# Prologue rework: start-up loads split over two DMA queues, first-batch normalisation shared between ScalarE and VectorE, earlier variance matmul, finer waits before the first t group

A Trainium2 kernel in raw Bass, reviewed for correctness before it was run.

## The reference

~~~python
import numpy as np
import jax
import jax.numpy as jnp
def _softmax(x, axis=-1):
    return jax.nn.softmax(x, axis=axis)
def _gelu(x):
    return jax.nn.gelu(x, approximate=True)
def _silu(x):
    return jax.nn.silu(x)
def _sigmoid(x):
    return jax.nn.sigmoid(x)
def _layernorm(x, axis=-1, eps=1e-5):
    m = jnp.mean(x, axis=axis, keepdims=True)
    v = jnp.var(x, axis=axis, keepdims=True)
    return (x - m) / jnp.sqrt(v + eps)
def _scatter_add(tgt, idx, src, axis=0):
    return tgt.at[idx].add(src)
def _segment_sum(src, seg, n):
    return jax.ops.segment_sum(src, seg, n)
kernel_name = 'mk_conv_seq_d1_conv_nchw512_3166ad'
def setup_inputs(seed: int = 0):
    np.random.seed(seed)
    _w = jnp.asarray
    def _rec_inputs():
        import jax
        import jax.numpy as jnp
        _gk = jax.random.key(seed)
        x = 7.22e-05 + 1 * jax.random.normal(jax.random.fold_in(_gk, 1), (16, 512, 32, 32), jnp.float32)
        return x
    x = _rec_inputs()
    def _L0_conv_setup():
        import jax, jax.numpy as jnp
        import numpy as np
        import math
        C = 512
        G = 32
        EPS = 1e-05
        def _group_norm(x, gamma, beta):
            b, c, h, w = x.shape
            xg = x.reshape(b, G, c // G * h * w)
            mu = jnp.mean(xg, axis=-1, keepdims=True)
            var = jnp.var(xg, axis=-1, keepdims=True)
            xn = ((xg - mu) / jnp.sqrt(var + EPS)).reshape(b, c, h, w)
            return xn * gamma[None, :, None, None] + beta[None, :, None, None]
        key = jax.random.key(seed)
        ks = jax.random.split(key, 7)
        B, H, W = (16, 32, 32)
        x = jax.random.normal(ks[0], (B, C, H, W), dtype=jnp.float32)
        gamma = jnp.ones((C,), dtype=jnp.float32)
        beta = jnp.zeros((C,), dtype=jnp.float32)
        fan = 1.0 / math.sqrt(C)
        qkv_w = jax.random.uniform(ks[1], (3 * C, C), minval=-fan, maxval=fan, dtype=jnp.float32)
        qkv_b = jax.random.uniform(ks[2], (3 * C,), minval=-fan, maxval=fan, dtype=jnp.float32)
        proj_w = jax.random.uniform(ks[3], (C, C), minval=-fan, maxval=fan, dtype=jnp.float32)
        proj_b = jax.random.uniform(ks[4], (C,), minval=-fan, maxval=fan, dtype=jnp.float32)
        return {'x': x, 'gamma': gamma, 'beta': beta, 'qkv_w': qkv_w, 'qkv_b': qkv_b, 'proj_w': proj_w, 'proj_b': proj_b}
    _L0_conv_all = _L0_conv_setup()
    _L0_conv_in = {k: v for k, v in _L0_conv_all.items() if k in ('gamma', 'beta', 'qkv_w', 'qkv_b', 'proj_w', 'proj_b', )}
    del _L0_conv_all
    return {
        "x": x,
        "L0_conv_gamma": _L0_conv_in["gamma"],
        "L0_conv_beta": _L0_conv_in["beta"],
        "L0_conv_qkv_w": _L0_conv_in["qkv_w"],
        "L0_conv_qkv_b": _L0_conv_in["qkv_b"],
        "L0_conv_proj_w": _L0_conv_in["proj_w"],
        "L0_conv_proj_b": _L0_conv_in["proj_b"],
    }
def reference(x, L0_conv_gamma, L0_conv_beta, L0_conv_qkv_w, L0_conv_qkv_b, L0_conv_proj_w, L0_conv_proj_b):
    import jax
    import jax.numpy as jnp
    def _L0_conv_ref(x, gamma, beta, qkv_w, qkv_b, proj_w, proj_b):
        import jax, jax.numpy as jnp
        import numpy as np
        import math
        C = 512
        G = 32
        EPS = 1e-05
        def _group_norm(x, gamma, beta):
            b, c, h, w = x.shape
            xg = x.reshape(b, G, c // G * h * w)
            mu = jnp.mean(xg, axis=-1, keepdims=True)
            var = jnp.var(xg, axis=-1, keepdims=True)
            xn = ((xg - mu) / jnp.sqrt(var + EPS)).reshape(b, c, h, w)
            return xn * gamma[None, :, None, None] + beta[None, :, None, None]
        b, c, h, w = x.shape
        hn = _group_norm(x, gamma, beta)
        qkv = jnp.einsum('bchw,oc->bohw', hn, qkv_w) + qkv_b[None, :, None, None]
        q, k, v = jnp.split(qkv, 3, axis=1)
        q = q.reshape(b, c, h * w).transpose(0, 2, 1)
        k = k.reshape(b, c, h * w).transpose(0, 2, 1)
        v = v.reshape(b, c, h * w).transpose(0, 2, 1)
        scale = 1.0 / math.sqrt(c)
        attn = jax.nn.softmax(jnp.einsum('bnc,bmc->bnm', q, k) * scale, axis=-1)
        out = jnp.einsum('bnm,bmc->bnc', attn, v)
        out = out.transpose(0, 2, 1).reshape(b, c, h, w)
        out = jnp.einsum('bchw,oc->bohw', out, proj_w) + proj_b[None, :, None, None]
        return x + out
    def _gn(v, G=32, eps=1e-5):
        B_, C_, H_, W_ = v.shape
        g = v.reshape(B_, G, C_ // G, H_, W_)
        m = jnp.mean(g, axis=(2, 3, 4), keepdims=True)
        s = jnp.var(g, axis=(2, 3, 4), keepdims=True)
        return ((g - m) / jnp.sqrt(s + eps)).reshape(v.shape)
    def _ln_c(v, eps=1e-6):
        m = jnp.mean(v, axis=1, keepdims=True)
        s = jnp.var(v, axis=1, keepdims=True)
        return (v - m) / jnp.sqrt(s + eps)
    def _ln_t(v, eps=1e-5):
        m = jnp.mean(v, axis=-1, keepdims=True)
        s = jnp.var(v, axis=-1, keepdims=True)
        return (v - m) / jnp.sqrt(s + eps)
    def _to_tokens(v):
        B_, C_, H_, W_ = v.shape
        return v.reshape(B_, C_, H_ * W_).transpose(0, 2, 1)
    def _from_tokens(t, like):
        B_, C_, H_, W_ = like.shape
        return t.transpose(0, 2, 1).reshape(B_, C_, H_, W_)
    x = _L0_conv_ref(x, L0_conv_gamma, L0_conv_beta, L0_conv_qkv_w, L0_conv_qkv_b, L0_conv_proj_w, L0_conv_proj_b)
    return x
_drawn_inputs = setup_inputs
def setup_inputs(seed=0):
    import zlib
    import numpy as np
    out = dict(_drawn_inputs(seed))
    spreads = {'L0_conv_gamma': (1.0, 0.6), 'L0_conv_beta': (0.0, 0.1)}
    factors = {'L0_conv_qkv_b': 3.791}
    for name, (base, spread) in spreads.items():
        noise = np.random.default_rng([zlib.crc32(name.encode()), seed]).standard_normal(out[name].shape)
        drawn = base * np.exp(spread * noise) if base else spread * noise
        out[name] = jnp.asarray(drawn.astype(out[name].dtype))
    for name, factor in factors.items():
        out[name] = (out[name] * factor).astype(out[name].dtype)
    return out
~~~

## The kernel before

This version passed the check below.

Parts that the change does not touch are left out, as marked.

~~~python
import math
from contextlib import ExitStack
import concourse.bass as bass
from concourse import mybir
def attention_block_kernel(nc, x, gamma, beta, qkv_w, qkv_b, proj_w, proj_b, out):
    fp32, fp16, i32 = mybir.dt.float32, mybir.dt.float16, mybir.dt.int32
    ALU, ACT, AX = mybir.AluOpType, mybir.ActivationFunctionType, mybir.AxisListType
    P = 128
    NB, C, HH, WW = x.shape
    N = HH * WW
    GROUP = C // 32
    EPS = 1e-5
    CT, MT = C // P, N // P
    H = 512
    NH = N // H
    KC = 2
    NK = MT // KC
    Q = 32
    SCALE = 1.0 / math.sqrt(C)
    XMAX = 128.0
    W_TOP = 2.0 ** 14
    T_TOP = 2.0 ** 15
    MAXES = 9
    SUMS = 10
    NEWTON = 4
    STATS = 9 + 3 * NEWTON
    U_SCALE = T_TOP / (C * XMAX * W_TOP)
    P_LOG = 11 * math.log(2.0)
    MB = 5
    BATCH = ([("s", i) for i in range(NH * MT)] + [("t", i) for i in range(CT * NH)]
             + [("o", i) for i in range(NH * CT)] + [("u", i) for i in range(MT)])
    LAST = [g for g in BATCH if g[0] in "so"]
    PROLOGUE = [g for g in BATCH if g[0] in "tu"]
    PER = {"s": NH * MT, "t": CT * NH, "o": NH * CT, "u": MT}
    assert len(BATCH) % MB == 0
    BASE = len(PROLOGUE) % MB
    x_d = x.rearrange("b (t p) h w -> b p t (h w)", p=P)
    out_d = out.rearrange("b (t p) h w -> b p t (h w)", p=P)
    ctx = ExitStack()
    with ctx:
        def sb(name, shape, dt=fp32):
            return ctx.enter_context(nc.sbuf_tensor(name, shape, dt))
        def pb(name):
            return ctx.enter_context(nc.psum_tensor(name, [P, 512], fp32))
        def sem(name):
            return ctx.enter_context(nc.semaphore(name))
        xs = [sb(f"x{p}", [P, CT, N]) for p in range(2)]
        xh = [sb(f"xh{p}", [P, CT, N], fp16) for p in range(2)]
        xl = [sb(f"xl{p}", [P, CT, N], fp16) for p in range(2)]
        xf = sb("xf", [P, 2, N])
        th = sb("th", [P, CT, N], fp16)
        tl = sb("tl", [P, CT, N], fp16)
        tf = sb("tf", [P, 4, H])
        uh = sb("uh", [P, MT, C], fp16)
        ul = sb("ul", [P, MT, C], fp16)
        sp = [sb(f"sp{h}", [P, MT, H]) for h in range(NH)]
        pf = sb("pf", [P, 2, KC, H])
        ah = sb("ah", [P, CT, C], fp16)
        al = sb("al", [P, CT, C], fp16)
        bh = sb("bh", [P, CT, C], fp16)
        bl = sb("bl", [P, CT, C], fp16)
# ... lines 62 to 136 left out
        stat_step, stat_pe = sem("stat_step"), sem("stat_pe")
        rs_ready, xf_done, xh_done, xl_done = sem("rs_ready"), sem("xf_done"), sem("xh_done"), sem("xl_done")
        g_step, g_ready = sem("g_step"), sem("g_ready")
        tf_done, tl_done, uh_done = sem("tf_done"), sem("tl_done"), sem("uh_done")
# ... lines 141 to 143 left out
        out_ready, stored, stored_last = sem("out_ready"), sem("stored"), sem("stored_last")
        def count(per, batch, off):
            reg, c = batch
            return per * c + off if reg is None else reg * per + (per * c + off)
        def wait(eng, s, per, batch, off):
            reg, c = batch
            if reg is None:
                if per * c + off > 0:
                    eng.wait_ge(s, per * c + off)
            else:
                assert per * (c + 1) + off > 0
                eng.wait_ge(s, count(per, batch, off))
        def parity(batch):
            reg, c = batch
            return c % 2 if reg is None else (c + 1) % 2
        def nxt(batch):
            return batch[0], batch[1] + 1
        def chunk(h, k):
            v = sp[h][:, KC * k:KC * k + KC, :].bitcast(fp16).rearrange("p a n -> p (a n)")
            return v[:, 0:KC * H], v[:, KC * H:2 * KC * H]
        def batches(eng, one):
            one((None, 0), False)
            with eng.Fori(1, NB - 2, 2) as r:
                one((r, 0), False)
                one((r, 1), False)
            one((None, NB - 1), True)
        block = ctx.enter_context(nc.Block())
        @block.sync
        def _(sp_eng):
            wv = qkv_w.rearrange("(s t p) c -> s p t c", s=3, p=P)
            sp_eng.dma_start(w_qkv[0], wv[0]).then_inc(wqk_in, 16)
            sp_eng.dma_start(w_qkv[1], wv[1]).then_inc(wqk_in, 16)
            sp_eng.dma_start(xs[0][:, :, :], x_d[0]).then_inc(x_in[0], 16)
            sp_eng.dma_start(w_p, proj_w.rearrange("(t p) c -> p t c", p=P)).then_inc(wp_in, 16)
            sp_eng.dma_start(w_qkv[2], wv[2]).then_inc(wv_in, 16)
            def one(b, last):
                if not last:
                    nxt_b = nxt(b)
                    if b[0] is None and b[1] == 0:
                        sp_eng.wait_ge(scratch_free, 1)
                    wait(sp_eng, out_ready, PER["o"], b, 0)
                    src = x_d[1] if b[0] is None else x_d[b[0] + nxt_b[1]]
                    sp_eng.dma_start(xs[parity(nxt_b)][:, :, :], src).then_inc(x_in[parity(nxt_b)], 16)
                for h in range(NH):
                    dst = out_d[b[1]] if b[0] is None else out_d[b[0] + b[1]]
                    if last and h == NH - 1:
                        for c in range(CT):
                            wait(sp_eng, out_ready, PER["o"], b, CT * h + c + 1)
                            sp_eng.dma_start(dst[:, c, h * H:(h + 1) * H], ob[:, c, :]).then_inc(stored_last, 16)
                    else:
                        wait(sp_eng, out_ready, PER["o"], b, CT * (h + 1))
                        sp_eng.dma_start(dst[:, :, h * H:(h + 1) * H], ob[:, :, :]).then_inc(stored, 16)
            batches(sp_eng, one)
            sp_eng.wait_ge(stored, 16 * (NH * NB - 1))
            sp_eng.wait_ge(stored_last, 16 * CT)
        @block.gpsimd
        def _(pool):
# ... lines 201 to 204 left out
            pool.wait_ge(masks, 2)
            nc.gpsimd.affine_select(out=ident[:, :], in_=ident[:, :], compare_op=ALU.not_equal, fill=1.0,
                                    base=0, pattern=[[-1, P]], channel_multiplier=1).then_inc(consts, 1)
            blocks = gmean[:, :].rearrange("p (g j) -> p g j", j=GROUP)
            nc.gpsimd.affine_select(out=blocks, in_=blocks, compare_op=ALU.is_ge, fill=0.0, base=0,
                                    pattern=[[-GROUP, P // GROUP], [0, GROUP]], channel_multiplier=1).then_inc(masks, 1)
            pool.wait_ge(masks, 3)
            nc.gpsimd.affine_select(out=blocks, in_=blocks, compare_op=ALU.is_ge, fill=0.0, base=GROUP - 1,
                                    pattern=[[GROUP, P // GROUP], [0, GROUP]], channel_multiplier=-1).then_inc(consts, 1)
            pool.wait_ge(am_ready, 1)
            nc.gpsimd.partition_all_reduce(amr[:, :], am[:, :], P, bass.bass_isa.ReduceOp.absmax).then_inc(absmax, 1)
            pool.wait_ge(bm_ready, 1)
            nc.gpsimd.partition_all_reduce(bmr[:, :], bm[:, :], P, bass.bass_isa.ReduceOp.absmax).then_inc(bsmax, 1)
        @block.scalar
        def _(act):
            act.dma_start(beta_row, beta.partition_broadcast(P)).then_inc(beta_in, 16)
            with nc.allow_non_contiguous_dma(reason="biases, a value per partition"):
                act.dma_start(qkvb[:, :], qkv_b.rearrange("(t p) -> p t", p=P)).then_inc(beta_in, 16)
                act.dma_start(gam[:, :], gamma.rearrange("(t p) -> p t", p=P)).then_inc(gamma_in, 16)
                act.dma_start(gam_row, gamma.partition_broadcast(P)).then_inc(gamma_in, 16)
                act.dma_start(projb[:, :], proj_b.rearrange("(t p) -> p t", p=P)).then_inc(projb_in, 16)
            def x_norm(bn, c):
                p = parity(bn)
                wait(act, rs_ready, 1, bn, 1)
                wait(act, xl_done, CT, bn, c - 1)
                nc.scalar.activation(xf[:, c % 2, :], xs[p][:, c, :], ACT.Identity,
                                     bias=nb[:, c:c + 1], scale=rs[:, c:c + 1]).then_inc(xf_done, 1)
                nc.scalar.activation(xh[p][:, c, :], xs[p][:, c, :], ACT.Identity,
                                     bias=nb[:, c:c + 1], scale=rs[:, c:c + 1]).then_inc(xh_done, 1)
            def t_group(bn, i, bk):
                ct, mh = i // NH, i % NH
                wait(act, full["t"], PER["t"], bn, i + 1)
                wait(act, tl_done, PER["t"], bn, i - 3)
                nc.scalar.activation(tf[:, i % 4, :], bk[:, :], ACT.Identity,
                                     bias=ta[:, ct:ct + 1], scale=ft[:, 0:1]).then_inc(tf_done, 1)
                nc.scalar.activation(th[:, ct, mh * H:(mh + 1) * H], bk[:, :], ACT.Identity,
                                     bias=ta[:, ct:ct + 1], scale=ft[:, 0:1]).then_inc(evac["t"], 1)
            def u_group(bn, i, bk):
                wait(act, full["u"], PER["u"], bn, i + 1)
                nc.scalar.activation(uh[:, i, :], bk[:, :], ACT.Copy, scale=U_SCALE).then_inc(uh_done, 1)
            def s_group(b, i, bk):
                h, mt = i // MT, i % MT
                wait(act, full["s"], PER["s"], b, i + 1)
                if i == 0:
                    wait(act, g_ready, 1, b, 1)
                if mt == 0:
                    wait(act, full["o"], PER["o"], b, CT * (h + 1) - PER["o"])
                nc.scalar.activation(sp[h][:, mt, :], bk[:, :], ACT.Identity,
                                     bias=gcol[:, mt:mt + 1]).then_inc(evac["s"], 1)
            def exps(b, h, k):
                n = NK * h + k
                wait(act, sub_done, NH * NK, b, n + 1)
                wait(act, sum_step, NH * SUMS, b, SUMS * h + (1 if k >= 2 else k + 2 - SUMS))
                nc.scalar.activation(pf[:, k % 2, :, :], sp[h][:, KC * k:KC * k + KC, :], ACT.Exp,
                                     bias=ebias[:, 0:1], scale=esc[:, 0:1]).then_inc(pf_done, 1)
            def high(b, h, k):
                wait(act, pf_done, NH * NK, b, NK * h + k + 1)
                hi, _ = chunk(h, k)
                nc.scalar.activation(hi, pf[:, k % 2, :, :].rearrange("p a n -> p (a n)"), ACT.Copy).then_inc(ph_done, 1)
            b0 = (None, 0)
            act.wait_ge(consts, 4)
            act.wait_ge(gamma_in, 32)
            for t in range(CT):
                act.wait_ge(set_full, CT + t + 1)
                nc.scalar.activation(w_pt[:, t, :], bank[(CT + t) % MB][:, :], ACT.Copy).then_inc(wpt_read, 1)
            act.wait_ge(a_scale, 1)
            nc.scalar.activation(ah[:, :, :], at32, ACT.Copy, scale=sc[:, 0:1]).then_inc(ah_done, 1)
            for c in range(CT):
                x_norm(b0, c)
            for t in range(CT):
                act.wait_ge(set_full, 2 * CT + t + 1)
                nc.scalar.activation(bt32[:, t, :], bank[(2 * CT + t) % MB][:, :], ACT.Copy,
                                     scale=gam[:, t:t + 1]).then_inc(bt_read, 1)
            act.wait_ge(ta_ready, 1)
            for i in range(CT):
                t_group(b0, i, bank[i % MB])
            act.wait_ge(b_scale, 1)
            nc.scalar.activation(bh[:, :, :], bt32, ACT.Copy, scale=sc[:, 2:3]).then_inc(bh_done, 1)
            for i in range(CT, PER["t"]):
                t_group(b0, i, bank[i % MB])
            for i in range(PER["u"]):
                u_group(b0, i, bank[(PER["t"] + i) % MB])
            def one(b, last):
                bn = nxt(b)
                seq = LAST if last else BATCH
                bk = {g: bank[(BASE + n) % MB] for n, g in enumerate(seq)}
                for i in range(MT):
# ... lines 292 to 294 left out
                for step in s1_order:
# ... lines 296 to 298 left out
                    elif step[0] == "X":
                        x_norm(bn, n)
                    else:
                        (exps if step[0] == "E" else high)(b, 0, n)
# ... lines 303 to 314 left out
        def _(dve):
            v = nc.vector
            steps = [0]
            def link(ins):
                steps[0] += 1
                ins.then_inc(set_step, 1)
                dve.wait_ge(set_step, steps[0])
            def stats(bn, i):
                p = parity(bn)
                if i == 0:
                    wait(dve, x_in[p], 8, bn, 16 - 8 * p)
                ins = v.bn_stats(st[:, i // 2, i % 2, :], xs[p][:, i // 2, (i % 2) * 512:(i % 2 + 1) * 512])
                if i == 2 * CT - 1:
# ... lines 328 to 332 left out
            def norm_b(bn):
# ... lines 334 to 337 left out
                wait(dve, stat_step, STATS, bn, 4)
                v.tensor_tensor(var[:, :], dev[:, :], dev[:, :], ALU.mult).then_inc(stat_step, 1)
                wait(dve, stat_step, STATS, bn, 5)
                v.tensor_tensor(dev[:, :], var[:, :], mv[:, :, 1], ALU.add).then_inc(stat_step, 1)
            def norm_c(bn):
                wait(dve, stat_pe, 2, bn, 2)
                v.tensor_scalar(var[:, :], ps_small[:, CT:2 * CT], EPS, None, ALU.add).then_inc(stat_step, 1)
                wait(dve, stat_step, STATS, bn, 7)
                v.tensor_single_scalar(nt[:, :].bitcast(i32), var[:, :].bitcast(i32), 1,
                                       ALU.logical_shift_right).then_inc(stat_step, 1)
                wait(dve, stat_step, STATS, bn, 8)
                v.tensor_scalar(rs[:, :].bitcast(i32), nt[:, :].bitcast(i32), -1.0, float(0x5F3759DF),
                                ALU.mult, ALU.add).then_inc(stat_step, 1)
                for k in range(NEWTON):
                    wait(dve, stat_step, STATS, bn, 9 + 3 * k)
                    v.tensor_tensor(nt[:, :], rs[:, :], rs[:, :], ALU.mult).then_inc(stat_step, 1)
                    wait(dve, stat_step, STATS, bn, 10 + 3 * k)
                    v.scalar_tensor_tensor(out=dev[:, :], in0=nt[:, :], scalar=-0.5, in1=var[:, :],
                                           op0=ALU.mult, op1=ALU.mult).then_inc(stat_step, 1)
                    wait(dve, stat_step, STATS, bn, 11 + 3 * k)
                    v.scalar_tensor_tensor(out=rs[:, :], in0=dev[:, :], scalar=1.5, in1=rs[:, :],
                                           op0=ALU.add, op1=ALU.mult).then_inc(stat_step, 1)
                wait(dve, stat_step, STATS, bn, STATS)
                v.scalar_tensor_tensor(out=nb[:, :], in0=mg[:, :], scalar=-1.0, in1=rs[:, :],
                                       op0=ALU.mult, op1=ALU.mult).then_inc(rs_ready, 1)
            def x_low(bn, c):
                p = parity(bn)
                wait(dve, xf_done, CT, bn, c + 1)
                wait(dve, xh_done, CT, bn, c + 1)
                v.tensor_tensor(xl[p][:, c, :], xf[:, c % 2, :], xh[p][:, c, :], ALU.subtract).then_inc(xl_done, 1)
            G = 11
            def g_columns(bn):
                x_b = xs[parity(bn)]
                v.tensor_tensor(gr[:, :], gw[:, :], rs[:, :], ALU.mult).then_inc(g_step, 1)
                v.tensor_tensor(gn[:, :], gw[:, :], nb[:, :], ALU.mult).then_inc(g_step, 1)
                wait(dve, g_step, G, bn, 2)
                v.tensor_reduce(g0[:, :], gn[:, :], axis=AX.X, op=ALU.add).then_inc(g_step, 1)
                wait(dve, g_step, G, bn, 3)
                v.tensor_scalar(gacc[:, :], x_b[:, 0, :], gr[:, 0:1], g0[:, 0:1], ALU.mult, ALU.add).then_inc(g_step, 1)
                for c in range(1, CT):
                    wait(dve, g_step, G, bn, 3 + c)
                    v.scalar_tensor_tensor(out=gacc[:, :], in0=x_b[:, c, :], scalar=gr[:, c:c + 1],
                                           in1=gacc[:, :], op0=ALU.mult, op1=ALU.add).then_inc(g_step, 1)
                flat = mx[:, :, :].rearrange("p a n -> p (a n)")
                wait(dve, g_step, G, bn, 7)
                v.transpose(flat, gacc[:, :]).then_inc(g_step, 1)
                wait(dve, g_step, G, bn, 8)
                v.tensor_reduce(gq[:, :], flat.rearrange("p (k i) -> p k i", i=Q), axis=AX.X,
                                op=ALU.add).then_inc(g_step, 1)
                wait(dve, g_step, G, bn, 9)
                for a in range(P // Q):
# ... lines 389 to 392 left out
                v.tensor_reduce(gs[:, :], gg[:, :, :].rearrange("p q m -> p m q"), axis=AX.X,
                                op=ALU.add).then_inc(g_step, 1)
                wait(dve, g_step, G, bn, 11)
                v.tensor_scalar(gcol[:, :], gs[:, :], gc[:, 0:1], None, ALU.add).then_inc(g_ready, 1)
            def t_low(bn, i):
                ct, mh = i // NH, i % NH
# ... lines 399 to 402 left out
            def u_low(bn, i, bk):
                wait(dve, uh_done, PER["u"], bn, i + 1)
                v.scalar_tensor_tensor(out=ul[:, i, :], in0=bk[:, :], scalar=U_SCALE, in1=uh[:, i, :],
                                       op0=ALU.mult, op1=ALU.subtract).then_inc(evac["u"], 1)
            def max_part(b, h, k):
                if k == 0:
# ... lines 409 to 415 left out
            def max_pair(b, h):
                wait(dve, max_step, NH * MAXES, b, MAXES * h + 3)
                v.tensor_tensor(mx[:, 0, :], mx[:, 0, :], mx[:, 1, :], ALU.max).then_inc(max_step, 1)
            def across(src, dst, op, b, step, per, c, done, invert=False):
                wait(dve, step, per, b, c)
                v.transpose(tr[:, :], src).then_inc(step, 1)
                wait(dve, step, per, b, c + 1)
                v.tensor_reduce(rq[:, :], tr[:, :].rearrange("p (k i) -> p k i", i=Q), axis=AX.X, op=op).then_inc(step, 1)
                wait(dve, step, per, b, c + 2)
                for q in range(P // Q):
                    ins = v.tensor_copy(rg[:, q, :], rq[Q * q:Q * q + Q, :])
                ins.then_inc(step, 1)
                wait(dve, step, per, b, c + 3)
                v.tensor_reduce(r1[:, :], rg[:, :, :].rearrange("p q k -> p k q"), axis=AX.X, op=op).then_inc(step, 1)
                wait(dve, step, per, b, c + 4)
                if invert:
                    v.reciprocal(r1[:, :], r1[:, :]).then_inc(step, 1)
                    c += 1
                    wait(dve, step, per, b, c + 4)
                for q in range(P // Q):
                    ins = v.tensor_copy(mb[Q * q:Q * q + Q, :], r1[:, :])
                ins.then_inc(step, 1)
                wait(dve, step, per, b, c + 5)
                v.transpose(dst.rearrange("p (k i) -> p k i", i=Q),
                            mb[:, :].unsqueeze(2).to_broadcast([P, H // Q, Q])).then_inc(done, 1)
# ... lines 441 to 448 left out
            def split(b, h, k):
# ... lines 450 to 453 left out
                if k == 1:
                    v.tensor_tensor(ps2[:, :, :], pf[:, 0, :, :], pf[:, 1, :, :], ALU.add).then_inc(sum_step, 1)
                elif k >= 2:
                    wait(dve, sum_step, a, b, c + k - 1)
                    v.tensor_tensor(ps2[:, :, :], ps2[:, :, :], pf[:, k % 2, :, :], ALU.add).then_inc(sum_step, 1)
            def inverse(b, h):
                wait(dve, sum_step, NH * SUMS, b, SUMS * h + 3)
                v.tensor_tensor(ps2[:, 0, :], ps2[:, 0, :], ps2[:, 1, :], ALU.add).then_inc(sum_step, 1)
                across(ps2[:, 0, :], rinv[h][:, :], ALU.add, b, sum_step, NH * SUMS, SUMS * h + 4, rinv_done, invert=True)
            def out_group(b, i, bk):
                h, c = i // CT, i % CT
                wait(dve, full["o"], PER["o"], b, i + 1)
                if c == 0:
                    wait(dve, rinv_done, NH, b, h + 1)
                    wait(dve, stored, 16 * NH, b, 16 * h)
                v.scalar_tensor_tensor(out=ob[:, c, :], in0=bk[:, :], scalar=cu[:, 0:1], in1=rinv[h][:, :],
                                       op0=ALU.mult, op1=ALU.mult).then_inc(evac["o"], 1)
                wait(dve, evac["o"], PER["o"], b, i + 1)
                v.scalar_tensor_tensor(out=ob[:, c, :], in0=ob[:, c, :], scalar=obias[:, c:c + 1],
                                       in1=xs[parity(b)][:, c, h * H:(h + 1) * H],
                                       op0=ALU.add, op1=ALU.add).then_inc(out_ready, 1)
            b0 = (None, 0)
            def bias_dots(s):
# ... lines 477 to 490 left out
            def powers(dst, src, top):
                link(v.reciprocal(s1[:, dst], src))
                link(v.tensor_scalar(s0[:, dst], s1[:, dst], top, None, ALU.mult))
                link(v.tensor_single_scalar(sc[:, dst].bitcast(i32), s0[:, dst].bitcast(i32), 0x7F800000, ALU.bitwise_and))
                link(v.reciprocal(si[:, dst], sc[:, dst]))
            dve.wait_ge(beta_in, 32)
            dve.wait_ge(wqk_in, 32)
            bias_dots(1)
            tile_sums(vec[:, 0, :], w_qkv[0], 1, vec_ready)
            dve.wait_ge(gamma_in, 32)
            for t in range(CT):
                dve.wait_ge(set_full, t + 1)
                v.scalar_tensor_tensor(out=at32[:, t, :], in0=bank[t % MB][:, :], scalar=gam[:, t:t + 1],
                                       in1=gam_row, op0=ALU.mult, op1=ALU.mult).then_inc(at_read, 1)
                dve.wait_ge(at_read, t + 1)
                link(v.tensor_reduce(tmax[:, t:t + 1], at32[:, t, :], axis=AX.X, op=ALU.max, apply_absolute_value=True))
                if t in (1, 2):
                    for i in range((t - 1) * CT, t * CT):
                        stats(b0, i)
            dve.wait_ge(stat_step, 1)
            norm_a(b0)
            dve.wait_ge(vec_full, 1)
            link(v.tensor_tensor(ta[:, :], ps_va[:, 0:CT], gam[:, :], ALU.mult))
            link(v.tensor_reduce(am[:, 0:1], tmax[:, :], axis=AX.X, op=ALU.max))
            v.tensor_reduce(am[:, 1:2], ta[:, :], axis=AX.X, op=ALU.max, apply_absolute_value=True).then_inc(am_ready, 1)
            norm_b(b0)
            dve.wait_ge(absmax, 1)
            link(v.tensor_scalar(s0[:, 0:1], amr[:, 0:1], 1e-30, None, ALU.max))
            powers(slice(0, 1), s0[:, 0:1], W_TOP)
            link(v.tensor_scalar(s1[:, 2:3], amr[:, 0:1], 1e-30, None, ALU.max))
            link(v.scalar_tensor_tensor(out=s0[:, 1:2], in0=s1[:, 2:3], scalar=C * XMAX, in1=amr[:, 1:2],
                                        op0=ALU.mult, op1=ALU.add))
            powers(slice(1, 2), s0[:, 1:2], T_TOP)
            v.tensor_tensor(ft[:, :], sc[:, 1:2], si[:, 0:1], ALU.mult).then_inc(a_scale, 1)
            norm_c(b0)
            dve.wait_ge(ah_done, 1)
            v.scalar_tensor_tensor(out=al[:, :, :], in0=at32, scalar=sc[:, 0:1], in1=ah[:, :, :],
                                   op0=ALU.mult, op1=ALU.subtract).then_inc(a_split, 1)
            for c in range(CT):
                x_low(b0, c)
            link(v.tensor_scalar(esc[:, :], si[:, 1:2], SCALE, None, ALU.mult))
            v.tensor_scalar(ta[:, :], ta[:, :], sc[:, 1:2], None, ALU.mult).then_inc(ta_ready, 1)
            dve.wait_ge(wv_in, 16)
            bias_dots(2)
            tile_sums(vec_o, w_pt, 2, vo_ready)
            dve.wait_ge(bt_read, CT)
            v.tensor_reduce(bm[:, :], bt32, axis=AX.XY, op=ALU.max, apply_absolute_value=True).then_inc(bm_ready, 1)
            t_low(b0, 0)
            t_low(b0, 1)
            dve.wait_ge(bsmax, 1)
            link(v.tensor_scalar(s0[:, 2:3], bmr[:, :], 1e-30, None, ALU.max))
            powers(slice(2, 3), s0[:, 2:3], W_TOP)
            v.tensor_scalar(cu[:, :], si[:, 2:3], 1.0 / U_SCALE, None, ALU.mult).then_inc(b_scale, 1)
            t_low(b0, 2)
            t_low(b0, 3)
            dve.wait_ge(bh_done, 1)
            v.scalar_tensor_tensor(out=bl[:, :, :], in0=bt32, scalar=sc[:, 2:3], in1=bh[:, :, :],
                                   op0=ALU.mult, op1=ALU.subtract).then_inc(scratch_free, 1)
            bias_dots(0)
            t_low(b0, 4)
            tile_sums(vec[:, 1, :], w_qkv[1], 0, vo_ready)
            link(v.tensor_tensor(prod[:, :], bt[:, 0:CT], bt[:, CT:2 * CT], ALU.mult))
            v.tensor_reduce(prod1[:, :], prod[:, :], axis=AX.X, op=ALU.add).then_inc(vo_ready, 1)
            for i in range(5, PER["t"]):
                t_low(b0, i)
            dve.wait_ge(projb_in, 16)
            dve.wait_ge(vo_full, 1)
            link(v.tensor_tensor(obias[:, :], ps_vb[:, 0:CT], projb[:, :], ALU.add))
            link(v.tensor_tensor(gw[:, :], ps_vb[:, CT:2 * CT], gam[:, :], ALU.mult))
            link(v.tensor_scalar(gw[:, :], gw[:, :], sc[:, 1:2], None, ALU.mult))
            link(v.tensor_scalar(gc[:, :], ps_vb[:, 2 * CT:2 * CT + 1], sc[:, 1:2], None, ALU.mult))
            for i in range(4):
                u_low(b0, i, bank[(PER["t"] + i) % MB])
            g_columns(b0)
            for i in range(4, PER["u"]):
                u_low(b0, i, bank[(PER["t"] + i) % MB])
            def one(b, last):
                bn = nxt(b)
# ... lines 569 to 627 left out
                if not last:
                    g_columns(bn)
                    for i in range(PER["u"]):
                        u_low(bn, i, bk["u", i])
            batches(dve, one)
        @block.tensor
        def _(pe):
            mm = nc.tensor.matmul
            def three(dst, parts, n):
                for k in range(n):
                    (wh, wl), (mh, ml) = parts(k)
                    mm(dst, wh, mh, start=(k == 0), stop=False)
                    mm(dst, wh, ml, start=False, stop=False)
                    ins = mm(dst, wl, mh, start=False, stop=(k == n - 1))
                return ins
            def t_group(bn, i, dst):
                ct, mh = i // NH, i % NH
                p = parity(bn)
                if i == 0:
                    wait(pe, xl_done, CT, bn, CT)
                w, m = slice(ct * P, ct * P + P), slice(mh * H, mh * H + H)
                three(dst[:, :], lambda k: ((ah[:, k, w], al[:, k, w]), (xh[p][:, k, m], xl[p][:, k, m])),
                      CT).then_inc(full["t"], 1)
            def u_group(bn, i, dst):
                p = parity(bn)
                w = slice(i * P, i * P + P)
                three(dst[:, :], lambda k: ((xh[p][:, k, w], xl[p][:, k, w]), (bh[:, k, :], bl[:, k, :])),
                      CT).then_inc(full["u"], 1)
            def s_group(b, i, dst):
                h, mt = i // MT, i % MT
                p = parity(b)
                if i == 0:
                    wait(pe, tl_done, PER["t"], b, PER["t"])
                w, n = slice(mt * P, mt * P + P), slice(h * H, h * H + H)
                three(dst[:, :], lambda k: ((th[:, k, w], tl[:, k, w]), (xh[p][:, k, n], xl[p][:, k, n])),
                      CT).then_inc(full["s"], 1)
            def o_group(b, i, dst):
                h, c = i // CT, i % CT
                w = slice(c * P, c * P + P)
                if i == 0:
                    wait(pe, evac["u"], PER["u"], b, PER["u"])
                for mt in range(MT):
                    hi, lo = chunk(h, mt // KC)
                    n = slice((mt % KC) * H, (mt % KC) * H + H)
                    if c == 0 and mt % KC == 0:
                        wait(pe, pl_done, NH * NK, b, NK * h + mt // KC + 1)
                    mm(dst[:, :], uh[:, mt, w], hi[:, n], start=(mt == 0), stop=False)
                    mm(dst[:, :], uh[:, mt, w], lo[:, n], start=False, stop=False)
                    ins = mm(dst[:, :], ul[:, mt, w], hi[:, n], start=False, stop=(mt == MT - 1))
                ins.then_inc(full["o"], 1)
            def group_means(bn):
                wait(pe, stat_step, STATS, bn, 2)
                mm(ps_small[:, 0:CT], gmean[:, :], mv[:, :, 0], start=True, stop=True).then_inc(stat_pe, 1)
            def group_vars(bn):
                wait(pe, stat_step, STATS, bn, 6)
                mm(ps_small[:, CT:2 * CT], gmean[:, :], dev[:, :], start=True, stop=True).then_inc(stat_pe, 1)
            b0 = (None, 0)
            pe.wait_ge(consts, 4)
            pe.wait_ge(wqk_in, 32)
            wq, wk, wv = w_qkv
            for t in range(CT):
                for o in range(CT):
                    ins = mm(bank[t][:, :], wk[:, o, t * P:t * P + P], wq[:, o, :], start=(o == 0), stop=(o == CT - 1))
                ins.then_inc(set_full, 1)
            pe.wait_ge(vec_ready, 1)
            for t in range(CT):
                ins = mm(ps_va[:, t:t + 1], vec[:, 0, t * P:t * P + P], ones[:, 0:1], start=True, stop=True)
            ins.then_inc(vec_full, 1)
            pe.wait_ge(wp_in, 16)
            for t in range(CT):
                g = CT + t
                if g >= MB:
                    pe.wait_ge(at_read, g - MB + 1)
                for o in range(CT):
                    ins = nc.tensor.transpose(bank[g % MB][:, o * P:o * P + P], w_p[:, o, t * P:t * P + P], ident[:, :])
                ins.then_inc(set_full, 1)
            group_means(b0)
            pe.wait_ge(wv_in, 16)
            pe.wait_ge(wpt_read, CT)
            pe.wait_ge(at_read, CT)
            for t in range(CT):
                for o in range(CT):
                    ins = mm(bank[(2 * CT + t) % MB][:, :], wv[:, o, t * P:t * P + P], w_pt[:, o, :],
                             start=(o == 0), stop=(o == CT - 1))
                ins.then_inc(set_full, 1)
                if t == 0:
                    group_vars(b0)
            pe.wait_ge(a_split, 1)
            pe.wait_ge(bt_read, CT)
            for g, (kind, i) in enumerate(PROLOGUE):
                if g >= MB:
                    k, j = PROLOGUE[g - MB]
                    pe.wait_ge(evac[k], j + 1)
                if (kind, i) == ("u", 0):
                    pe.wait_ge(vo_ready, 3)
                    for t in range(CT):
                        mm(ps_vb[:, t:t + 1], vec_o[:, t * P:t * P + P], ones[:, 0:1], start=True, stop=True)
                        mm(ps_vb[:, CT + t:CT + t + 1], vec[:, 1, t * P:t * P + P], ones[:, 0:1], start=True, stop=True)
                    mm(ps_vb[:, 2 * CT:2 * CT + 1], ones[:, :], prod1[:, :], start=True, stop=True).then_inc(vo_full, 1)
                    pe.wait_ge(scratch_free, 1)
                (t_group if kind == "t" else u_group)(b0, i, bank[g % MB])
            def one(b, last):
                bn = nxt(b)
                seq = LAST if last else BATCH
                for n, (kind, i) in enumerate(seq):
                    if n >= MB:
                        k, j = seq[n - MB]
                        if k in "so":
                            wait(pe, evac[k], PER[k], b, j + 1)
                        else:
                            wait(pe, evac[k], PER[k], bn, j + 1)
                    else:
                        k, j = BATCH[n - MB]
                        wait(pe, evac[k], PER[k], b, j + 1)
                    dst = bank[(BASE + n) % MB]
                    if kind == "s":
# ... lines 744 to 746 left out
                        if i == 6 and not last:
                            group_vars(bn)
                    elif kind == "t":
                        t_group(bn, i, dst)
# ... lines 751 to 755 left out
_INS = ["x", "L0_conv_gamma", "L0_conv_beta", "L0_conv_qkv_w", "L0_conv_qkv_b", "L0_conv_proj_w", "L0_conv_proj_b"]
def kernel(**inputs):
# ... lines 758 to 763 left out
    for name in _INS:
        a = _np.ascontiguousarray(inputs[name])
        arrays[f"in_{name}"] = a
        args.append(nc.dram_tensor(f"in_{name}", a.shape, _mybir.dt.from_np(a.dtype), kind="ExternalInput").ap())
    shape = arrays["in_x"].shape
    args.append(nc.dram_tensor("out_0", shape, _mybir.dt.float32, kind="ExternalOutput").ap())
# ... lines 770 to 773 left out
~~~

## The change

The change shortens the start-up path before the first batch's t groups. The loads of x, `proj_w` and the value weights move to the ACT queue beside the q and k weights on the SP queue. For batch 0, VectorE computes the fp32 normalised tile `xf` while ScalarE computes only the fp16 half `xh`, so neither stalls on the other's slot turnover. The variance matmul is issued two matmuls into the first value-weight group, `esc` and `ta` are scaled earlier, and the first t group waits for each channel tile of `xl` as it needs it.

~~~diff
--- before.py
+++ after.py
@@ -34,8 +34,9 @@
     PER = {"s": NH * MT, "t": CT * NH, "o": NH * CT, "u": MT}
     assert len(BATCH) % MB == 0
     BASE = len(PROLOGUE) % MB
     x_d = x.rearrange("b (t p) h w -> b p t (h w)", p=P)
+    w_parts = qkv_w.rearrange("(s t p) c -> s p t c", s=3, p=P)
     out_d = out.rearrange("b (t p) h w -> b p t (h w)", p=P)
     ctx = ExitStack()
     with ctx:
         def sb(name, shape, dt=fp32):
@@ -169,14 +170,12 @@
             one((None, NB - 1), True)
         block = ctx.enter_context(nc.Block())
         @block.sync
         def _(sp_eng):
-            wv = qkv_w.rearrange("(s t p) c -> s p t c", s=3, p=P)
-            sp_eng.dma_start(w_qkv[0], wv[0]).then_inc(wqk_in, 16)
-            sp_eng.dma_start(w_qkv[1], wv[1]).then_inc(wqk_in, 16)
-            sp_eng.dma_start(xs[0][:, :, :], x_d[0]).then_inc(x_in[0], 16)
-            sp_eng.dma_start(w_p, proj_w.rearrange("(t p) c -> p t c", p=P)).then_inc(wp_in, 16)
-            sp_eng.dma_start(w_qkv[2], wv[2]).then_inc(wv_in, 16)
+            with nc.allow_non_contiguous_dma(reason="gamma, a value per partition"):
+                sp_eng.dma_start(gam[:, :], gamma.rearrange("(t p) -> p t", p=P)).then_inc(gamma_in, 16)
+            sp_eng.dma_start(w_qkv[0], w_parts[0]).then_inc(wqk_in, 16)
+            sp_eng.dma_start(w_qkv[1], w_parts[1]).then_inc(wqk_in, 16)
             def one(b, last):
                 if not last:
                     nxt_b = nxt(b)
                     if b[0] is None and b[1] == 0:
@@ -219,10 +218,12 @@
         def _(act):
             act.dma_start(beta_row, beta.partition_broadcast(P)).then_inc(beta_in, 16)
             with nc.allow_non_contiguous_dma(reason="biases, a value per partition"):
                 act.dma_start(qkvb[:, :], qkv_b.rearrange("(t p) -> p t", p=P)).then_inc(beta_in, 16)
-                act.dma_start(gam[:, :], gamma.rearrange("(t p) -> p t", p=P)).then_inc(gamma_in, 16)
                 act.dma_start(gam_row, gamma.partition_broadcast(P)).then_inc(gamma_in, 16)
+                act.dma_start(xs[0][:, :, :], x_d[0]).then_inc(x_in[0], 16)
+                act.dma_start(w_p, proj_w.rearrange("(t p) c -> p t c", p=P)).then_inc(wp_in, 16)
+                act.dma_start(w_qkv[2], w_parts[2]).then_inc(wv_in, 16)
                 act.dma_start(projb[:, :], proj_b.rearrange("(t p) -> p t", p=P)).then_inc(projb_in, 16)
             def x_norm(bn, c):
                 p = parity(bn)
                 wait(act, rs_ready, 1, bn, 1)
@@ -268,10 +269,12 @@
                 act.wait_ge(set_full, CT + t + 1)
                 nc.scalar.activation(w_pt[:, t, :], bank[(CT + t) % MB][:, :], ACT.Copy).then_inc(wpt_read, 1)
             act.wait_ge(a_scale, 1)
             nc.scalar.activation(ah[:, :, :], at32, ACT.Copy, scale=sc[:, 0:1]).then_inc(ah_done, 1)
+            act.wait_ge(rs_ready, 1)
             for c in range(CT):
-                x_norm(b0, c)
+                nc.scalar.activation(xh[0][:, c, :], xs[0][:, c, :], ACT.Identity,
+                                     bias=nb[:, c:c + 1], scale=rs[:, c:c + 1]).then_inc(xh_done, 1)
             for t in range(CT):
                 act.wait_ge(set_full, 2 * CT + t + 1)
                 nc.scalar.activation(bt32[:, t, :], bank[(2 * CT + t) % MB][:, :], ACT.Copy,
                                      scale=gam[:, t:t + 1]).then_inc(bt_read, 1)
@@ -521,16 +524,20 @@
             link(v.scalar_tensor_tensor(out=s0[:, 1:2], in0=s1[:, 2:3], scalar=C * XMAX, in1=amr[:, 1:2],
                                         op0=ALU.mult, op1=ALU.add))
             powers(slice(1, 2), s0[:, 1:2], T_TOP)
             v.tensor_tensor(ft[:, :], sc[:, 1:2], si[:, 0:1], ALU.mult).then_inc(a_scale, 1)
+            v.tensor_scalar(esc[:, :], si[:, 1:2], SCALE, None, ALU.mult)
+            v.tensor_scalar(ta[:, :], ta[:, :], sc[:, 1:2], None, ALU.mult).then_inc(ta_ready, 1)
             norm_c(b0)
             dve.wait_ge(ah_done, 1)
             v.scalar_tensor_tensor(out=al[:, :, :], in0=at32, scalar=sc[:, 0:1], in1=ah[:, :, :],
                                    op0=ALU.mult, op1=ALU.subtract).then_inc(a_split, 1)
             for c in range(CT):
+                if c >= 1:
+                    dve.wait_ge(xl_done, c)
+                v.tensor_scalar(xf[:, c % 2, :], xs[0][:, c, :], rs[:, c:c + 1], nb[:, c:c + 1],
+                                ALU.mult, ALU.add).then_inc(xf_done, 1)
                 x_low(b0, c)
-            link(v.tensor_scalar(esc[:, :], si[:, 1:2], SCALE, None, ALU.mult))
-            v.tensor_scalar(ta[:, :], ta[:, :], sc[:, 1:2], None, ALU.mult).then_inc(ta_ready, 1)
             dve.wait_ge(wv_in, 16)
             bias_dots(2)
             tile_sums(vec_o, w_pt, 2, vo_ready)
             dve.wait_ge(bt_read, CT)
@@ -642,13 +649,14 @@
                 return ins
             def t_group(bn, i, dst):
                 ct, mh = i // NH, i % NH
                 p = parity(bn)
-                if i == 0:
-                    wait(pe, xl_done, CT, bn, CT)
                 w, m = slice(ct * P, ct * P + P), slice(mh * H, mh * H + H)
-                three(dst[:, :], lambda k: ((ah[:, k, w], al[:, k, w]), (xh[p][:, k, m], xl[p][:, k, m])),
-                      CT).then_inc(full["t"], 1)
+                def parts(k):
+                    if i == 0:
+                        wait(pe, xl_done, CT, bn, k + 1)
+                    return (ah[:, k, w], al[:, k, w]), (xh[p][:, k, m], xl[p][:, k, m])
+                three(dst[:, :], parts, CT).then_inc(full["t"], 1)
             def u_group(bn, i, dst):
                 p = parity(bn)
                 w = slice(i * P, i * P + P)
                 three(dst[:, :], lambda k: ((xh[p][:, k, w], xl[p][:, k, w]), (bh[:, k, :], bl[:, k, :])),
@@ -708,11 +716,11 @@
             for t in range(CT):
                 for o in range(CT):
                     ins = mm(bank[(2 * CT + t) % MB][:, :], wv[:, o, t * P:t * P + P], w_pt[:, o, :],
                              start=(o == 0), stop=(o == CT - 1))
+                    if (t, o) == (0, 1):
+                        group_vars(b0)
                 ins.then_inc(set_full, 1)
-                if t == 0:
-                    group_vars(b0)
             pe.wait_ge(a_split, 1)
             pe.wait_ge(bt_read, CT)
             for g, (kind, i) in enumerate(PROLOGUE):
                 if g >= MB:
~~~

## The check

The check is the build for the chip, then a run in the instruction-level simulator with its race detector on. The run must end, and the outputs must be finite and agree with the reference within bounds. The ways it can end:

A. it passes
B. a data race: two accesses to the same memory (SBUF, PSUM or DRAM) that nothing orders, a PSUM bank conflict among them
C. a semaphore race: a wait that different increments can meet, or an increment or clear that is not ordered with a wait and can change what the wait sees
D. deadlock or hang: instructions wait on each other for ever, whether the build finds the cycle, the simulator stops, or the run times out
E. NaN or inf turns up in an output or on the way
F. wrong values: finite, but they differ from the reference by more than the check allows
G. a read of memory that was never written or still holds another tile's data, or an access out of bounds
H. the build refuses the kernel: no space, an operand or instruction that the hardware rules do not allow, or a check of the builder such as low-precision accumulation
I. the chip stops the program with an error

## The review, before the run

**Least trusted: `nb` on VectorE, batch 0.** `norm_c(b0)` ends with the write of `nb`, signalled by `.then_inc(rs_ready, 1)`. Its last wait, `stat_step` at `STATS` = 21, covers `rs` but not `nb`.

VectorE then runs `dve.wait_ge(ah_done, 1)`, the `al` subtraction, and for c = 0 the new `v.tensor_scalar(xf[:, c % 2, :], xs[0][:, c, :], rs[:, c:c + 1], nb[:, c:c + 1], ...)`. The only wait inside the loop is under `if c >= 1`, so c = 0 has none.

- `ah_done` does not help. ScalarE increments it after `a_scale` and before its own `act.wait_ge(rs_ready, 1)`, so it says nothing about `nb`.
- `x_low(b0, 0)` waits on `xh_done`, which does follow `rs_ready`, but only after the `tensor_scalar` has been issued.
- In the old code ScalarE was the first reader of `nb` and waited on `rs_ready`. The later VectorE reader, `g_columns`, was covered through `xh_done`. The new reader has no such path.

Every other visible same-engine read-after-write in this kernel has a wait, for example `link`, the `stat_step` chain, `evac["o"]` before `ob` is read again, and ScalarE's own `pf_done` in `high`. The Trainium skill's VectorE page states that the drain does not make a same-engine read-after-write safe, a `[P,1]` scalar operand included. It also says that one intervening op hid the effect on silicon, and `al` is such an op. A detector that accepts only semaphore order would still report the pair. The simulated values would probably be right.

**`xf` slots.** The VectorE write is ordered before `x_low` by `xf_done` ≥ c+1. Slot reuse at c = 2 and 3 is covered by `xl_done` ≥ c. ScalarE's batch-1 `x_norm` waits for `xl_done` ≥ 3 at c = 0 and ≥ 4 at c = 1, which frees slots 0 and 1. Safe.

**`xf_done` with two producers.** VectorE supplies 1 to 4 and ScalarE 5 onward. ScalarE's fifth comes after `full["t"]`, which follows `xl_done` = 4, so no early wait can be met by it. Safe.

**`xh`.** Four increments of `xh_done` are kept, and ScalarE waits on `rs_ready` first. Safe.

**DMA semaphores.**
- `gamma_in` now gets 16 from each queue, and both waits ask for the full 32.
- `x_in[0]` gets its first 16 from the ACT queue. The next 16 come from SP for batch 2, after `out_ready` ≥ 8. VectorE's waits are 16 and then 32. Safe.
- `wp_in` and `wv_in` keep their counts.

**`esc` and `ta`.** `si` and `sc` are linked before use. `esc` has no increment, but `ta_ready` on the next VectorE instruction covers it, as the existing "only the last copy increments" loops do. The earlier read of `ta` into `am` is ordered through `am_ready` and `absmax`. `link` counts dynamically, so one link fewer is harmless.

**`group_vars` inside an open group.** It writes `ps_small`, not `bank[3]`, which holds the open accumulation, so its start flag clears other bits. `ins` is reassigned at o = 2 and 3, so `set_full` still marks the group's end. `stat_step` ≥ 6 needs only `set_full` ≤ 4, `vec_full` and `group_means`, all issued earlier. No cycle.

**First t group.** `parts(k)` waits for `xl_done` ≥ 4·batch+k+1 before reading tile k. `x_low` itself waited on `xh_done`, so `xh` is covered too. Later groups follow the wait for all four. The waits are weaker than before, so no new deadlock arises.

**Banks.** Value groups use banks 3, 4, 0 and 1. `bt_read` ≥ 4 guards their reuse by t groups.

**Numerics.** The values that VectorE and ScalarE compute for `xf` and `xh` may differ by fp32 rounding only, before `xh` is rounded to fp16, and `xl` absorbs it.

A 23, B 64, C 5, D 2, E 1, F 1, G 2, H 1, I 1

Forecast: B.

## The result

The version failed with a data race.

~~~text
RaceCondition: Single-core race (core 0)
READ(nb) without proper synchronization with prior op WRITE(nb) which is DVE instruction #70, but this READ is only synchronized with DVE instructions through #69.
Prior Instruction I-1014 : DVE TensorScalarPtr wait:S[stat_step]>=21 out=[dt.float32@nb_set:[[4, 128], [1, 4]]] in=[dt.float32@mg_set:[[4, 128], [1, 4]], -1, dt.float32@rs_set:[[4, 128], [1, 4]]] op0=AluOpType.mult reverse0=False op1=AluOpType.mult reverse1=False apply_transpose=False is_tensor_scalar_addr=False is_scalar_tensor_tensor=True is_tensor_tensor_scan=False negate_second_output=False  update:S[rs_ready]++1
Current Instruction I-1017 : DVE TensorScalarPtr out=[dt.float32@xf_set:[[2048, 128], [1, 1024]]] in=[dt.float32@x0_set:[[4096, 128], [1, 1024]], dt.float32@rs_set:[[4, 128], [1, 1]], dt.float32@nb_set:[[4, 128], [1, 1]]] op0=AluOpType.mult reverse0=False op1=AluOpType.add reverse1=False apply_transpose=False is_tensor_scalar_addr=False is_scalar_tensor_tensor=False is_tensor_tensor_scan=False negate_second_output=False  update:S[xf_done]++1
~~~

## The repair

A later version passed the same check. Against the failing version:

~~~diff
--- before.py
+++ after.py
@@ -525,18 +525,19 @@
                                         op0=ALU.mult, op1=ALU.add))
             powers(slice(1, 2), s0[:, 1:2], T_TOP)
             v.tensor_tensor(ft[:, :], sc[:, 1:2], si[:, 0:1], ALU.mult).then_inc(a_scale, 1)
             v.tensor_scalar(esc[:, :], si[:, 1:2], SCALE, None, ALU.mult)
             v.tensor_scalar(ta[:, :], ta[:, :], sc[:, 1:2], None, ALU.mult).then_inc(ta_ready, 1)
             norm_c(b0)
             dve.wait_ge(ah_done, 1)
             v.scalar_tensor_tensor(out=al[:, :, :], in0=at32, scalar=sc[:, 0:1], in1=ah[:, :, :],
                                    op0=ALU.mult, op1=ALU.subtract).then_inc(a_split, 1)
+            dve.wait_ge(rs_ready, 1)
             for c in range(CT):
                 if c >= 1:
                     dve.wait_ge(xl_done, c)
                 v.tensor_scalar(xf[:, c % 2, :], xs[0][:, c, :], rs[:, c:c + 1], nb[:, c:c + 1],
                                 ALU.mult, ALU.add).then_inc(xf_done, 1)
                 x_low(b0, c)
             dve.wait_ge(wv_in, 16)
             bias_dots(2)
             tile_sums(vec_o, w_pt, 2, vo_ready)
~~~

## Why

**The fault.** For batch 0 the change moves the computation of `xf` from ScalarE to VectorE, so VectorE now reads `nb`, which VectorE itself has just written. Nothing on VectorE waits for that write before the first such read.

The write is the last instruction of `norm_c(b0)`, the one that ends in `.then_inc(rs_ready, 1)`. It waits on `stat_step` at `STATS` = 9 + 3·4 = 21. That value is reached by the last Newton step, which writes `rs`, so the wait proves `rs` complete. The `nb` write raises only `rs_ready`.

After it, VectorE's code order is:

1. `dve.wait_ge(ah_done, 1)`
2. the subtraction that writes `al`
3. trip c = 0 of the new loop, `v.tensor_scalar(xf[:, c % 2, :], xs[0][:, c, :], rs[:, c:c + 1], nb[:, c:c + 1], ...)`

`ah_done` gives no order to `nb`. ScalarE writes `ah` after `act.wait_ge(a_scale, 1)` and only then runs its own `act.wait_ge(rs_ready, 1)`. The loop's own wait stands under `if c >= 1`, so trip 0 has none. The wait on `xh_done`, which would carry the order, sits in `x_low(b0, 0)`, after the read.

**The message.** It names this pair. I-1014 is the `nb` write, with `wait:S[stat_step]>=21` and `update:S[rs_ready]++1`. I-1017 reads `x0`, `rs` and `nb`, writes `xf`, and is printed with no wait. The write is DVE instruction #70 and the reader is synchronized "through #69". The instruction just before the `nb` write in the code is the last `rs` write, which is what the 21 stands for. That is why the message names `nb` and not `rs`, although both are scalar operands of the same instruction.

**Which trip.** The printed access pattern shows no column offset, but the code leaves only c = 0. From c = 1 on, `dve.wait_ge(xl_done, c)` follows an `x_low` that waited on `xh_done`. That count comes from ScalarE after its wait on `rs_ready`.

In the earlier kernel the first reader of `nb` was ScalarE behind `rs_ready`, and VectorE's `g_columns` came after `xh_done` and after `link` waits on VectorE instructions later than the `nb` write. That version passed.

**The repair.** It is one line, `dve.wait_ge(rs_ready, 1)`, before the loop. At that place `rs_ready` can be raised only by the batch-0 `nb` write, so the value 1 means that this write is complete. The wait cannot hang, because the `nb` write stands earlier in VectorE's own stream and depends on nothing after the wait.

This cures the race, since the engine now really waits for the write. No other line differs between the failing and the passing version. The queue split, the moved `esc` and `ta`, the earlier `group_vars` and the per-tile `xl_done` waits all stay in the version that passed.

**Not settled.** The run stopped at the race, so it does not show what values the failing version would have produced.

## On a chip

Probably no visible harm: the Trainium skill's VectorE page reports stale `[P,1]` scalar reads between two consecutive VectorE ops without a semaphore, and says one intervening VectorE op removed the effect; here the `al` subtraction stands between. That is a measurement and not a guarantee, the same page says the drain does not make such a read safe, and no chip run of this kernel is shown.

## The review in hindsight

The review forecast B and named the exact pair. The deciding step was to ask what each wait before the new reader proves. `stat_step` at 21 "covers `rs` but not `nb`", and `ah_done` is raised before ScalarE's own wait on `rs_ready`, so it "says nothing about `nb`". The message's "#70" against "through #69" is that same distinction.

It also did not let the `al` instruction in between count as ordering. It kept what the silicon tolerates apart from what a detector accepts, and so chose a race and not wrong values.

Its verdicts of safe on the DMA counts, `xf_done` with two producers, `group_vars` and the first t group fit the later version, which kept all of those and passed. No real flaw stands out.

## What to carry to other kernels

When work moves to another engine, list every operand of the moved instruction and find anew the wait that orders it after its writer, because the old engine's wait does not move with it. If the new engine is also the writer, program order is not enough: the read needs a semaphore wait that covers the last write, or an explicit drain after that write. A wait proves only what was finished before the increment it waits for, and the last write of a chain may signal a different semaphore from the steps before it. In a loop whose wait is under `if c >= 1`, check trip 0 by itself.
